# A change to a kernel

A Trainium2 kernel in raw Bass. Each change is traced through the code before it is run; then its result is given, and at the end why.

## The inputs

The reference program's inputs, by name, type and shape:

~~~text
x: float32 [8, 256, 320]
ctx_768: float32 [8, 77, 192]
L0_xattn_Wq: float32 [320, 320]
L0_xattn_Wk: float32 [192, 320]
L0_xattn_Wv: float32 [192, 320]
L0_xattn_Wq_ca: float32 [4, 320]
L0_xattn_Wk_ca: float32 [192, 320]
L0_xattn_Wv_ca: float32 [192, 320]
L0_xattn_Wout: float32 [320, 320]
L0_xattn_b_out: float32 [320]
L1_xattn_Wq: float32 [320, 320]
L1_xattn_Wk: float32 [192, 320]
L1_xattn_Wv: float32 [192, 320]
L1_xattn_Wo: float32 [320, 320]
L1_xattn_bo: float32 [320]
~~~

## The kernel

This version passes the check below. Parts that the changes do not touch are left out, as marked.

~~~python
import concourse.bass as bass
from concourse import mybir
from contextlib import ExitStack
import numpy as np
B, SQ, H = 8, 256, 320
CTX, CAD, T = 77, 192, 4
QT = SQ // 128
CK = CAD // 2
HEADS0, D0, KEYS0 = 8, 40, CTX - T
HEADS1, D1, KEYS1 = 20, 16, CTX
HG0 = [3, 3, 2]
G0 = [h * D0 for h in HG0]
CCOL = HEADS0 * CAD
NC = CCOL // 128
PAIRS = HEADS0 // 2
HT = HEADS0 * T
SCALE0, SCALE1 = float(D0) ** -0.5, float(D1) ** -0.5
# ... lines 18 to 20 left out
KB, XK = 220, HEADS0 * (D0 + 1) + 24
HEADS_OF_TILE = [[0, 2, 4], [1, 3, 5], [6, 7]]
STRIPS1 = [(t, s) for t in range(3) for s in range(4)]
SLOTS, LAST = B + 2, B - 1
# ... lines 25 to 28 left out
SMALL = {"ident": 128, "head0": 3, "head8k": 24, "head8v": 24, "head96": HEADS0, "par": 2, "bias1": 3}
def job_order():
    out = []
    def jobs(batch, name, *idx):
        out.extend((name, i, batch) for i in (idx or (0,)))
    for i in range(SLOTS):
        b, c, d, e = i, i - 1, i - 2, i - 3
        s1, s2, s3, s4 = b < B, 0 <= c < B, 0 <= d < B, 0 <= e < B
        if i == 0:
            jobs(0, "K0", *range(6))
# ... lines 39 to 53 stand in the diff
            jobs(d, "SC1", *range(8))
        if s1:
            jobs(b, "CS", *range(6))
        if s4 and s1:
            jobs(e, "OUT", 1)
# ... lines 59 to 61 left out
        if s3:
            jobs(d, "SC1", 8, 9, 10, 11)
        if d == LAST:
            for k in range(3):
                jobs(d, "DN", k)
                jobs(d, "PVD", k)
            jobs(e, "OUT", 0, 1)
# ... lines 69 to 77 stand in the diff
            jobs(d, "PV1", *(range(3) if s4 else range(1)))
        if s1:
# ... lines 80 to 83 left out
        if s2 and s1:
            jobs(c, "S2")
        if s4 and s1:
            jobs(e, "OUT", 0)
        elif s3 and not s4:
            jobs(d, "PV1", 1, 2)
        if i == 1:
            jobs(0, "K1", *range(6))
        if s2 and s1:
# ... lines 93 to 96 left out
        if s1:
            jobs(b, "SC0", 0, 1, 2, 3)
            jobs(b, "CT", *range(6))
            jobs(b, "PV0", 0, 1)
        if b == LAST:
# ... lines 102 to 115 stand in the diff
    c = {}
    c["ident"] = np.eye(128)
    head0, head8k, head8v = np.zeros((128, 3)), np.zeros((128, 3, 8)), np.zeros((128, 3, 8))
    for r in range(120):
        head0[r, r // D0] = 1
    for g in range(3):
        for r in range(G0[g]):
            head8k[r, g, HO0[g] + r // D0] = 1
            head8v[r, g, HEADS_OF_TILE[g][r % HG0[g]]] = 1
# ... lines 125 to 130 left out
    c["head0"], c["head8k"], c["head8v"], c["head96"], c["par"] = head0, head8k.reshape(128, -1), head8v.reshape(128, -1), head96, par
# ... lines 132 to 142 left out
def xattn_kernel(nc, t):
# ... lines 144 to 146 left out
    with es:
# ... lines 148 to 155 left out
        ident, head0, head8k, head8v, head96, par, bias1 = (small[:, a:a + n] for a, n in zip(o, SMALL.values()))
        head8k, head8v = (m.rearrange("p (g h) -> p g h", g=3) for m in (head8k, head8v))
        sel = sb("sel", [128, 6, KEYS1], bf16)
        expand = sb("expand", [96, 2, SQ])
        wq0hi, wq0lo = (sb(n, [128, 3, WQ0C], f32r) for n in ("wq0hi", "wq0lo"))
# ... lines 161 to 165 left out
        kt0hi = sb("kt0hi", [120, B, 3, KEYS0], f32r)
        kbd0 = sb("kbd0", [120, 2 * KB + 146], f32r)
        k0s = [sb(f"k0s{i}", [128, STACK, KEYS0], f32r) for i in range(2)]
        kp1 = sb("kp1", [128, B, 5 * KEYS1])
        v0 = sb("v0", [KEYS0, B * HEADS0 * 41 + 24])
# ... lines 171 to 173 left out
        xhi, xlo = sb("xhi", [128, 3, SQ], f32r), sb("xlo", [128, 2, SQ], f32r)
        x1hi, x1lo = xhi, xlo
# ... lines 176 to 180 left out
        q0 = sb("q0", [120, 2, 3, SQ], f32r)
        q0hi, q0lo = q0[:, 0, :, :], q0[:, 1, :, :]
# ... lines 183 to 190 left out
        p0 = prob[0:KEYS0, QT * CCOL:QT * CCOL + HEADS0 * SQ].rearrange("p (h q) -> p h q", q=SQ)
        u0, u1, uc = sb("u0", [128, 4, SQ]), sb("u1", [128, 5, SQ]), sb("uc", [128, PAIRS, CAD])
        rb0, rb1, rbc = sb("rb0", [128, 3, SQ]), sb("rb1", [128, 3, SQ]), sb("rbc", [128, PAIRS, CAD])
        den0, rec0 = sb("den0", [128, 16]), sb("rec0", [128, 16])
        den1, rec1 = sb("den1", [128, 40]), sb("rec1", [128, 40])
        denc, recc = sb("denc", [128, 12]), sb("recc", [128, 12])
# ... lines 197 to 205 left out
        wk0, wv0, wk1 = inside(v1, 3 * PAIRS * 128), inside(flat(atu1)), inside(flat(q1), 0, WQ1C)
# ... lines 207 to 215 left out
        k2bd, v2bd = u0, atu0
# ... lines 217 to 225 left out
        k_d, q_d = dram("k0_scratch", (120, 2, B, 3 * KEYS0)), dram("q0_scratch", (120, 2, 3 * SQ))
# ... lines 227 to 246 left out
        q_st, q0s_in, mtc_in = sem("q0_stored"), sem("q0_stack_loaded"), sem("mtc_placed")
        den0_in, den1_in, denc_in = (sem(n) for n in ("den0_gathered", "den1_gathered", "denc_gathered"))
# ... lines 249 to 264 left out
        def drained(eng, name, batch, *idx):
            for i in idx:
                n = JOB[name, i, batch]
                eng.wait_ge(free[n % 8], n // 8 + 1)
# ... lines 269 to 272 left out
        def full_of(name, i, batch):
            return full[JOB[name, i, batch] % 8]
# ... lines 275 to 278 left out
        def _(sp):
# ... lines 280 to 283 left out
            def load_k0s(b):
                sp.dma_start(k0s[b % 2][0:2 * D0, :, :].bitcast(f32).rearrange("p (h g) k -> p h (g k)", g=3),
                             k_d.rearrange("(h d) v b n -> (d v) b h n", d=D0)[:, b]).then_inc(k0s_in[b % 2], 16)
                sp.dma_start(k0s[b % 2][2 * D0:3 * D0, :, :].bitcast(f32).rearrange("p (h g) k -> p h (g k)", g=3),
                             klo_d.rearrange("(h d) b n -> d b h n", d=D0)[:, b]).then_inc(k0s_in[b % 2], 16)
# ... lines 289 to 301 left out
            weight(wv0, "wv0", wv0_in)
# ... lines 303 to 306 left out
            drained(sp, "K0", 0, *range(6))
            for dst, part in ((k_d[:, 0], kt0hi[:, :, :, :].bitcast(f32)), (k_d[:, 1], kt0hi[:, :, :, :].bitcast(f32)), (klo_d, kt0lo)):
                sp.dma_start(dst.rearrange("r b n -> r (b n)"), part.rearrange("p b g k -> p (b g k)")).then_inc(k_st, 16)
            for i in range(SLOTS):
                b, c, d, e = i, i - 1, i - 2, i - 3
                s1, s2, s3, s4 = b < B, 0 <= c < B, 0 <= d < B, 0 <= e < B
# ... lines 313 to 320 left out
                def spread_reciprocals1():
# ... lines 322 to 324 left out
                    heads = r1_d.rearrange("s (j q) -> (s j) q", q=SQ)
                    for k in range(2):
# ... lines 327 to 335 stand in the diff
                def load_v2w(n):
                    sp.dma_start(wo0[96:128, :, 2, :].bitcast(f32), v_d[n]).then_inc(v2w_in, 16)
# ... lines 338 to 344 left out
                                     rc_d[odd].unsqueeze(0).to_broadcast([48, PAIRS * CAD])).then_inc(rbc_in, 16)
                if s2 and s1:
# ... lines 347 to 360 stand in the diff
                    load_k0s(0)
                if s1:
                    sp.wait_ge(q_st, 16 * (b + 1))
                    rows = q_d.rearrange("(h d) v n -> (d v) h n", d=D0)
# ... lines 365 to 375 stand in the diff
                    sp.dma_start(cast[96:97, :].bitcast(f32), mtc[:, :].bitcast(f32)).then_inc(mtc_in, 16)
                if i == 0:
# ... lines 378 to 380 left out
                    sp.dma_start(sel_whole, t["sel"]).then_inc(sel_in, 16)
# ... lines 382 to 390 stand in the diff
                    load_xkeys(b)
                if s3 and d < LAST:
# ... lines 393 to 400 left out
                if s2 and b + 1 < B:
                    drained(sp, "O", c, 0, 1, 2)
                    load_xt(b + 1)
                if i == 0:
                    drained(sp, "V2W", 0, 0, 1)
# ... lines 406 to 408 left out
                    sp.wait_ge(wlo_ready, 2)
# ... lines 410 to 421 stand in the diff
                    store_out(e)
# ... lines 423 to 430 stand in the diff
                    rows = u0_d.rearrange("r (j q) -> (r j) q", q=SQ)
                    for odd in range(2):
                        sp.dma_start(atu0[0:120, odd, :], rows[192 * odd:192 * odd + 120]).then_inc(at0u_in, 16)
                    sp.dma_start(atu0[0:80, 2, :], u0b_d.rearrange("(o r) q -> r o q", o=2)[0:D0]).then_inc(at0u_in, 16)
# ... lines 435 to 438 left out
                    for odd in range(2):
                        sp.dma_start(rb0[0:120, odd, :], r0_d[odd].rearrange("(j q) -> j q", q=SQ)[0:3].unsqueeze(0).to_broadcast([D0, 3, SQ])).then_inc(rb0_in, 16)
                    sp.dma_start(rb0[0:80, 2, :], r0_d[:, 3 * SQ:4 * SQ].unsqueeze(0).to_broadcast([D0, 2, SQ])).then_inc(rb0_in, 16)
# ... lines 442 to 447 left out
        def _(pe):
            mm, tr = nc.tensor.matmul, nc.tensor.transpose
            opened = [0]
            def use(name, i, batch):
                n = JOB[name, i, batch]
                assert n == opened[0], (name, i, batch)
                opened[0] += 1
                if n >= 8:
                    pe.wait_ge(free[n % 8], n // 8)
                return bank[n % 8]
            def products(out, whi, wlo, hi, lo, cols):
                for k in range(2):
                    mm(out, whi[:, k, cols], hi[:, k, :], start=k == 0, stop=False)
                    mm(out, whi[:, k, cols], lo[:, k, :], start=False, stop=False)
                    mm(out, wlo[:, k, cols], hi[:, k, :], start=False, stop=False)
                mm(out, whi[:, 2, cols], hi[:, 2, :], start=False, stop=False)
                return mm(out, wlo[:, 2, cols], hi[:, 2, :], start=False, stop=True)
            def setup_k0():
                pe.wait_ge(wk0_in, 16)
                for i in range(6):
# ... lines 468 to 470 left out
                    ps = use("K0", i, 0)
                    for j in range(2):
                        last = mm(ps[0:G0[g], 0:4 * KEYS0], wk0[:, j, GO0[g]:GO0[g] + G0[g]],
                                  enc[:, j, 4 * half:4 * half + 4, 0:KEYS0], start=j == 0, stop=j == 1)
                    last.then_inc(full_of("K0", i, 0), 1)
            def setup_k1():
                pe.wait_ge(wk1_in, 16)
                for i in range(6):
                    m, half = divmod(i, 2)
                    ps = use("K1", i, 0)
                    for j in range(2):
                        last = mm(ps[:, 0:4 * KEYS1], wk1[:, j, 128 * m:128 * m + 128], enc[:, j, 4 * half:4 * half + 4, :], start=j == 0, stop=j == 1)
                    last.then_inc(full_of("K1", i, 0), 1)
            def setup_v(name, w, keys, first, last_):
                for b in range(first, last_):
                    ps = use(name, b, 0)
                    for j in range(2):
                        last = mm(ps[0:keys, 0:H], enc[:, j, b, 0:keys], w[:, j, :], start=j == 0, stop=j == 1)
                    last.then_inc(full_of(name, b, 0), 1)
            def setup_ca():
                pe.wait_ge(wkca_in, 32)
                for i, w in enumerate((wkca, wvca)):
                    ps = use("CA", i, 0)
                    for g in range(3):
                        for j in range(2):
                            last = mm(ps[0:G0[g], g * B * T:(g + 1) * B * T], w[:, j, GO0[g]:GO0[g] + G0[g]],
                                      enc[:, j, :, KEYS0:CTX], start=j == 0, stop=j == 1)
                    last.then_inc(full_of("CA", i, 0), 1)
            def setup_ca_products():
                pe.wait_ge(wq0t_in, 16)
                drained(pe, "CA", 0, 0, 1)
                for half in range(2):
                    ps = use("WK2", half, 0)
                    for e in range(2):
                        p = 2 * half + e
                        for g in range(3):
                            last = mm(ps[:, e * B * HT:(e + 1) * B * HT], wq0t[0:G0[g], g, p * 128:(p + 1) * 128],
                                      k2bd[0:G0[g], g, :], start=g == 0, stop=g == 2)
                    last.then_inc(full_of("WK2", half, 0), 1)
                pe.wait_ge(wo0_in, 16)
                for half in range(2):
                    ps = use("V2W", half, 0)
                    for g in range(3):
                        last = mm(ps[:, 0:WOC], v2bd[0:G0[g], g, 128 * half:128 * (half + 1)], wo0w[0:G0[g], g, :],
                                  start=g == 0, stop=g == 2)
                    last.then_inc(full_of("V2W", half, 0), 1)
            for i in range(SLOTS):
                b, c, d, f = i, i - 1, i - 2, i - 3
                s1, s2, s3, s4 = b < B, 0 <= c < B, 0 <= d < B, 0 <= f < B
                def layer1_scores(first, last_):
                    jobs = [(use("SC1", j, d), j) + STRIPS1[j] for j in range(first, last_)]
                    heads = 2 if first < 8 else 1
                    for e in range(heads):
                        for ps, j, t_, s in jobs:
                            r = slice(32 * s, 32 * s + 32)
                            mm(ps[0:KEYS1, e * SQ:(e + 1) * SQ], kp1[r, d, (2 * t_ + e) * KEYS1:(2 * t_ + e + 1) * KEYS1], q1[r, t_, :], start=True, stop=False)
                        for ps, j, t_, s in jobs:
                            last = mm(ps[0:KEYS1, e * SQ:(e + 1) * SQ], sel[32 * s:32 * s + 12, 2 * t_ + e, :], mt1[32 * s:32 * s + 12, :],
                                      start=False, stop=True)
                            if e == heads - 1:
                                last.then_inc(full_of("SC1", j, d), 1)
                def ca_maxima(first, last_):
                    for j in range(first, last_):
                        ps = use("CS", j, b)
# ... lines 535 to 537 left out
                        last.then_inc(full_of("CS", j, b), 1)
                def output_projection(k, f):
                    pe.wait_ge(at1hi_ready, f + 1)
                    pe.wait_ge(at1lo_ready, f + 1)
                    ps = use("OUT", k, f)
                    if k == 0:
                        for m in range(2):
                            last = products(ps[:, m * SQ:(m + 1) * SQ], wo1hi, wo1lo, at1hi, at1lo, slice(128 * m, 128 * m + 128))
                    else:
                        last = products(ps[0:64, 0:SQ], wo1hi, wo1lo, at1hi, at1lo, slice(256, 320))
                    last.then_inc(full_of("OUT", k, f), 1)
                def channel_products():
                    pe.wait_ge(hsc_ready, c + 1)
                    if c == 0:
                        drained(pe, "WK2", 0, 0, 1)
                    ps = use("S2", 0, c)
                    for half in range(2):
                        for p in range(PAIRS):
                            last = mm(ps[0:96, half * HT:(half + 1) * HT], uc[:, p, half * 96:(half + 1) * 96], wk2[:, p, c * HT:(c + 1) * HT],
                                      start=p == 0, stop=p == PAIRS - 1)
                    last.then_inc(full_of("S2", 0, c), 1)
                def expansion():
# ... lines 560 to 562 left out
                    ps = use("EX", 0, c)
# ... lines 564 to 566 left out
                    last.then_inc(full_of("EX", 0, c), 1)
                def output_projection_0():
# ... lines 569 to 574 left out
                    outs = [use("O", m, c)[:, 0:SQ] for m in range(3)]
                    for m in range(3):
                        cols = slice(128 * m, 128 * m + 128)
# ... lines 578 to 581 left out
                    drained(pe, "EX", c, 0)
                    for m in range(3):
                        cols = slice(128 * m, 128 * m + 128)
                        mm(outs[m], wo0hi[:, 2, cols], at0hi[:, 2, :], start=False, stop=False)
                        mm(outs[m], wo0hi[:, 2, cols], at0lo[:, 2, :], start=False, stop=False)
                        mm(outs[m], wo0lo[:, 2, cols], at0hi[:, 2, :], start=False, stop=True).then_inc(full_of("O", m, c), 1)
                if d == LAST - 1:
# ... lines 589 to 595 stand in the diff
                    pe.wait_ge(wlo_ready, 1)
                if s1:
                    pe.wait_ge(xhi_ready, b + 1)
                    pe.wait_ge(xlo_ready, b + 1)
                    ps = use("Q", 0, b)
# ... lines 601 to 606 stand in the diff
                    for q in range(QT):
                        last = tr(ps[:, q * 128:(q + 1) * 128], negm1[:, q, :], ident[:, :])
# ... lines 609 to 620 stand in the diff
                if s3:
                    drained(pe, "M1", d, 0)
# ... lines 623 to 626 left out
                def last_values(k):
                    drained(pe, "SC1", d, *range(4 * k, 4 * k + 4))
                    if k == 0:
                        pe.wait_ge(vz_ready, 1)
                    for name in ("DN", "PVD"):
                        ps = use(name, k, d)
# ... lines 633 to 637 left out
                        last.then_inc(full_of(name, k, d), 1)
                if s1:
                    pe.wait_ge(cast_ready, b + 1)
                    drained(pe, "Q", b, 1)
                    pe.wait_ge(g_copied, b + 1)
                    ca_maxima(0, 6)
                if s4 and s1:
                    output_projection(1, f)
# ... lines 646 to 648 left out
                if s3:
                    layer1_scores(8, 12)
                if d == LAST:
                    for k in range(3):
                        last_values(k)
                    for k in range(2):
                        output_projection(k, f)
                if s1:
                    pe.wait_ge(q0hi_ready, b + 1)
                    pe.wait_ge(kbd0_ready, b + 1)
                    for j in range(3):
                        ps = use("SM", j, b)
                        for q, g in (((j, 0), (j, 1)) if j < 2 else ((0, 2), (1, 2))):
                            n, k = (KB, KB * g) if j < 2 else (146, 146 * q)
# ... lines 663 to 671 stand in the diff
                    drained(pe, "SC1", d, *range((9, 11, 12)[k]))
                    ps = use("PV1", k, d)
# ... lines 674 to 678 left out
                    last.then_inc(full_of("PV1", k, d), 1)
                if s3 and d < LAST:
                    layer1_values(0)
                    if s4:
                        layer1_values(1)
                        layer1_values(2)
                if s1:
                    drained(pe, "SM", b, 0, 1, 2)
                    drained(pe, "CS", b, *range(6))
                    if b == 0:
                        pe.wait_ge(small_in, 16)
                    ps = use("M0", 0, b)
                    for q in range(QT):
                        tr(ps[0:STACK, q * 128:(q + 1) * 128], negm0[:, q, :, :].rearrange("p h g -> p (h g)"), ident[:, :])
                    tr(ps[0:NC, SQ:SQ + 128], negmc[:, :], ident[:, :]).then_inc(full_of("M0", 0, b), 1)
                if i == 0:
                    setup_ca_products()
                if s2 and s1:
                    channel_products()
                if s4 and s1:
                    output_projection(0, f)
                elif s3 and not s4:
# ... lines 701 to 704 left out
                if s2 and s1:
                    expansion()
                    output_projection_0()
                if d == LAST:
                    outs = [(use("OUL", m, d)[0:r, 0:SQ], slice(128 * m, 128 * m + r)) for m, r in enumerate((128, 128, 64))]
# ... lines 710 to 717 left out
                    for m, (out, cols) in enumerate(outs):
                        mm(out, wo1hi[:, 2, cols], lasthi[:, 2, :], start=False, stop=False)
                        mm(out, wo1lo[:, 2, cols], lasthi[:, 2, :], start=False, stop=True).then_inc(full_of("OUL", m, d), 1)
                if s1:
                    pe.wait_ge(q0s_in, 48 * (b + 1))
                    pe.wait_ge(k0s_in[b % 2], 32 * (b // 2 + 1))
                    for j in range(4):
                        ps = use("SC0", j, b)
                        for e in range(2):
                            g, h = divmod(2 * j + e, 3)
                            last = mm(ps[0:KEYS0, e * SQ:(e + 1) * SQ], k0s[b % 2][0:121, 3 * h + g, :], q0s[:, 3 * h + g, :], start=True, stop=True)
                        last.then_inc(full_of("SC0", j, b), 1)
                    pe.wait_ge(mtc_in, 16 * (b + 1))
                    for k in range(3):
                        for q in range(QT):
                            ps = use("CT", 2 * k + q, b)
                            mm(ps[:, :], gst[:, q * 128:(q + 1) * 128], cast[:, k * 512:(k + 1) * 512], start=True, stop=True)\
                                .then_inc(full_of("CT", 2 * k + q, b), 1)
                    for k in range(2):
                        drained(pe, "SC0", b, 2 * k, 2 * k + 1)
                        if b == k == 0:
                            drained(pe, "V0", 0, *range(B))
                            pe.wait_ge(pool_init, 1)
                        ps = use("PV0", k, b)
# ... lines 742 to 746 left out
                        last.then_inc(full_of("PV0", k, b), 1)
                def channel_values(j):
                    drained(pe, "CT", b, *(range(4), range(4, 6))[j])
                    ps = use("CU", j, b)
                    for e in range(2):
                        for k in range(QT):
                            for odd in range(2):
                                h = 4 * j + 2 * e + odd
                                last = mm(ps[64 * odd:64 * odd + 64, e * CAD:(e + 1) * CAD], xkeys[:, k, (D0 + 1) * h:(D0 + 1) * h + 64],
                                          pc[:, k, h * CAD:(h + 1) * CAD], start=k == 0, stop=k == QT - 1)
                    last.then_inc(full_of("CU", j, b), 1)
# ... lines 758 to 761 left out
                if s2:
                    pe.wait_ge(x1lo_ready, c + 1)
                    ps = use("Q1", 0, c)
                    for m in range(2):
                        last = products(ps[:, m * SQ:(m + 1) * SQ], wq1hi, wq1lo, x1hi, x1lo, slice(128 * m, 128 * m + 128))
# ... lines 767 to 775 stand in the diff
                    drained(pe, "Q1", c, 0, 1)
                    if c == 0:
                        drained(pe, "K1", 0, *range(6))
                    for q in range(QT):
                        banks = [use("SM1", 4 * q + s, c) for s in range(4)]
                        for t_, s in STRIPS1:
                            r = slice(32 * s, 32 * s + 32)
                            n = 2 * KEYS1 if t_ < 2 else KEYS1
                            last = mm(banks[s][:, t_ * 154:t_ * 154 + n], q1[r, t_, q * 128:(q + 1) * 128], kp1[r, c, 2 * t_ * KEYS1:2 * t_ * KEYS1 + n], start=True, stop=True)
                            if t_ == 2:
# ... lines 786 to 791 stand in the diff
                return nc.scalar.activation(out, in_, ACT.Copy)
            def split_x(b):
                act.wait_ge(xt_in, 16 * (b + 1))
                copy(flat(xhi), flat(xt[b % 2])).then_inc(xhi_ready, 1)
# ... lines 796 to 801 left out
            split_x(0)
            act.wait_ge(wq0_in, 16)
            copy(flat(wq0hi), wq0w.rearrange("p g n -> p (g n)")).then_inc(whi_ready, 1)
            act.wait_ge(dve_init, 1)
            for i in range(6):
                half, g = divmod(i, 3)
                is_full(act, "K0", i, 0)
                copy(kt0hi[0:G0[g], 4 * half:4 * half + 4, g, :], ps_of("K0", i, 0)[0:G0[g], 0:4 * KEYS0].rearrange("p (b k) -> p b k", b=4))\
                    .then_inc(khi_ready, 1)
            for i in range(SLOTS):
                b, c, d, f = i, i - 1, i - 2, i - 3
                s1, s2, s3, s4 = b < B, 0 <= c < B, 0 <= d < B, 0 <= f < B
                if s1:
                    is_full(act, "Q", 0, b)
                    copy(q0hi[0:120, 0:2, :].rearrange("p g q -> p (g q)"), ps_of("Q", 0, b)[0:120, :]).then_inc(q0hi_ready, 1)
                    is_full(act, "Q", 1, b)
                    ps = ps_of("Q", 1, b)
# ... lines 819 to 822 left out
                if i == 0:
                    act.wait_ge(wo0_in, 16)
                    copy(wo0hi, wo0w).then_inc(whi_ready, 1)
                    for k in range(B):
                        is_full(act, "V0", k, 0)
                        copy(v0[:, 328 * k:328 * k + 328].rearrange("p (h d) -> p h d", d=41)[:, :, 0:D0],
                             ps_of("V0", k, 0)[0:KEYS0, 0:H].rearrange("p (h d) -> p h d", d=D0)).then_inc(free_of("V0", k, 0), 1)
# ... lines 830 to 833 left out
                    split_x(1)
# ... lines 835 to 837 left out
                if i == 1:
                    for k in range(B):
                        is_full(act, "V1", k, 0)
                        copy(v1[0:KEYS1, 340 * k:340 * k + 340].rearrange("p (h d) -> p h d", d=17)[:, :, 0:D1],
                             ps_of("V1", k, 0)[0:KEYS1, 0:H].rearrange("p (h d) -> p h d", d=D1)).then_inc(free_of("V1", k, 0), 1)
# ... lines 843 to 846 left out
                def exp2():
                    drained(act, "S2", c, 0)
                    nc.scalar.activation(e2[:, :, :], sh2[:, :, :], ACT.Exp, scale=SCALE0).then_inc(e2_ready, 1)
                if s2 and not s1:
                    copy_rows()
                    exp2()
                if s3:
# ... lines 854 to 859 stand in the diff
                    copy(u1[:, 2 * k:2 * k + n, :].rearrange("p a q -> p (a q)"), ps_of("PV1", k, d)[:, 0:n * SQ]).then_inc(free_of("PV1", k, d), 1)
                if s3 and d < LAST:
                    if d:
                        act.wait_ge(u1_st, 64 * d)
                        act.wait_ge(den1_in, 16 * d)
                    copy_values(0)
# ... lines 866 to 871 stand in the diff
                        copy(lasthi[:, k, :], whole[:, k, :]).then_inc(lasthi_ready, 1)
                if s2 and s1:
                    exp2()
# ... lines 875 to 880 stand in the diff
                        act.wait_ge(wlo_ready, 1)
                    for j in range(4):
                        is_full(act, "SC0", j, b)
                        nc.scalar.activation(p0[:, 2 * j:2 * j + 2, :].rearrange("p h q -> p (h q)"), ps_of("SC0", j, b)[0:KEYS0, :], ACT.Exp, scale=SCALE0)\
                            .then_inc(free_of("SC0", j, b), 1)
                if s1:
# ... lines 887 to 894 left out
                    if b:
                        act.wait_ge(u0_st, 32 * b)
                        act.wait_ge(den0_in, 16 * b)
                    for k in range(2):
# ... lines 899 to 908 stand in the diff
                if s2:
# ... lines 910 to 913 left out
                if i and b + 1 < B:
                    split_x(b + 1)
                if b < LAST:
                    if c >= 0:
                        drained(act, "S2", c, 0)
# ... lines 919 to 927 left out
        def _(dve):
# ... lines 929 to 944 left out
            tt(flat(wq0lo), wq0w.rearrange("p g n -> p (g n)"), flat(wq0hi).bitcast(f32), ALU.subtract).then_inc(wlo_ready, 1)
            for i in range(6):
                half, g = divmod(i, 3)
                dve.wait_ge(khi_ready, i + 1)
                tt(kt0lo[0:G0[g], 4 * half:4 * half + 4, g, :], ps_of("K0", i, 0)[0:G0[g], 0:4 * KEYS0].rearrange("p (b k) -> p b k", b=4),
                   kt0hi[0:G0[g], 4 * half:4 * half + 4, g, :].bitcast(f32), ALU.subtract).then_inc(free_of("K0", i, 0), 1)
            def mask_ca(i, mask, dst):
                is_full(dve, "CA", i, 0)
                for g in range(3):
                    r = G0[g]
                    last = tt(dst[0:r, g, :].rearrange("p (b h t) -> p b h t", b=B, h=HEADS0),
                              ps_of("CA", i, 0)[0:r, g * B * T:(g + 1) * B * T].rearrange("p (b t) -> p b t", t=T).unsqueeze(2).to_broadcast([r, B, HEADS0, T]),
                              mask[0:r, g, :].unsqueeze(1).unsqueeze(3).to_broadcast([r, B, HEADS0, T]), ALU.mult)
                last.then_inc(free_of("CA", i, 0), 1)
            for i in range(SLOTS):
                b, c, d, f = i, i - 1, i - 2, i - 3
                s1, s2, s3, s4 = b < B, 0 <= c < B, 0 <= d < B, 0 <= f < B
# ... lines 962 to 966 left out
                def layer1_maxima(q):
                    for s in range(4):
                        is_full(dve, "SM1", 4 * q + s, c)
                        reduce_max_neg(negm1[:, q, 32 * s:32 * s + 5], ps_of("SM1", 4 * q + s, c)[:, 0:5 * KEYS1].rearrange("p (h k) -> p h k", k=KEYS1))\
                            .then_inc(free_of("SM1", 4 * q + s, c), 1)
                def layer1_out(k, f):
                    drained(dve, "O", f, 0, 1, 2)
                    is_full(dve, "OUT", k, f)
                    for m in (0, 1) if k == 0 else (2,):
                        r = 128 if m < 2 else 64
                        last = nc.vector.scalar_tensor_tensor(out=x1[f % 3][0:r, m, :], in0=ps_of("OUT", k, f)[0:r, (m % 2) * SQ:(m % 2 + 1) * SQ],
                                                              scalar=bias1[0:r, m:m + 1], in1=x1[f % 3][0:r, m, :], op0=ALU.add, op1=ALU.add)
                    last.then_inc(free_of("OUT", k, f), 1)
# ... lines 980 to 984 left out
                def channel_reciprocals(n):
                    dve.wait_ge(denc_in, 16 * (n + 1))
                    nc.vector.reciprocal(recc[:, :], denc[:, :]).then_inc(recc_ready, 1)
                def layer1_reciprocals():
                    dve.wait_ge(den1_in, 16 * (d + 1))
                    nc.vector.reciprocal(rec1[:, :], den1[:, :]).then_inc(rec1_ready, 1)
                def layer1_rows(n):
                    dve.wait_ge(at1u_in, 48 * (n + 1))
                    dve.wait_ge(rb1_in, 64 * (n + 1))
                    tt(flat(atu1), flat(atu1), flat(rb1), ALU.mult).then_inc(at1_step, 1)
                    dve.wait_ge(at1_step, n + 1)
                    cp(flat(at1hi), flat(atu1)).then_inc(at1hi_ready, 1)
# ... lines 997 to 1018 stand in the diff
                    ca_maxima(*range(6))
                if s4 and s1:
                    layer1_out(1, f)
                if s1:
                    for j in range(3):
                        is_full(dve, "SM", j, b)
                        ps = ps_of("SM", j, b)
                        if j < 2:
                            dst = negm0[:, j, :, 0:2].rearrange("p h g -> p g h")
                            src = ps[:, 0:2 * KB].rearrange("p (g k) -> p g k", g=2)[:, :, 0:219].rearrange("p g (h k) -> p g h k", k=KEYS0)
                        else:
                            dst = negm0[:, :, 0:2, 2]
                            src = ps[:, 0:292].rearrange("p (q h k) -> p q h k", q=2, k=KEYS0)
                        reduce_max_neg(dst, src).then_inc(free_of("SM", j, b), 1)
                if i == 1:
                    layer0_rows()
                if s2 and s1:
                    dve.wait_ge(rbc_in, 32 * (c + 1))
                    tt(flat(uc), flat(uc), flat(rbc), ALU.mult).then_inc(hsc_ready, 1)
                if i == 0:
                    mask_ca(0, head8k, k2bd)
                    mask_ca(1, head8v, v2bd)
                if s1:
                    is_full(dve, "M0", 0, b)
                    cp(mtc[:, :], ps_of("M0", 0, b)[0:NC, SQ:SQ + 128])
                    cp(mt0[:, :], ps_of("M0", 0, b)[0:STACK, 0:SQ]).then_inc(free_of("M0", 0, b), 1)
                if s2:
                    is_full(dve, "S2", 0, c)
                    s2t = ps_of("S2", 0, c)[0:96, 0:2 * HT].rearrange("p (h t) -> p h t", t=T)
                    nc.vector.reduce_max(mx2[:, :], s2t, AX).then_inc(soft2, 1)
# ... lines 1049 to 1054 stand in the diff
                    nc.vector.reduce_sum(sum2[:, :], e2[:, :, :], AX).then_inc(soft2, 1)
                    dve.wait_ge(soft2, 3 * c + 2)
# ... lines 1057 to 1059 left out
                if s4 and s1:
                    layer1_out(0, f)
# ... lines 1062 to 1077 left out
                if s2:
# ... lines 1079 to 1083 left out
                if s3 and s1:
                    layer1_reciprocals()
                if s2:
# ... lines 1087 to 1091 left out
                    drained(dve, "O", c, 0, 1, 2)
# ... lines 1093 to 1097 left out
                if s3 and s1:
# ... lines 1099 to 1105 stand in the diff
                        nc.vector.reciprocal(rden[:, k, :], ps_of("DN", k, d)[:, 0:SQ]).then_inc(free_of("DN", k, d), 1)
                        drained(dve, "DN", d, k)
                        is_full(dve, "PVD", k, d)
                        tt(whole[:, k, :], ps_of("PVD", k, d)[:, 0:SQ], rden[:, k, :], ALU.mult).then_inc(free_of("PVD", k, d), 1)
                if d == LAST:
                    layer1_out(0, f)
                    layer1_out(1, f)
                    drained(dve, "O", d, 0, 1, 2)
                    for m, r in enumerate((128, 128, 64)):
# ... lines 1115 to 1124 stand in the diff
                    cp(mrnd[:, :, :, :], strips[:, :, :, 0:6]).then_inc(m_rounded, 1)
                    dve.wait_ge(m_rounded, c + 1)
                    tt(strips[:, :, :, 6:12], strips[:, :, :, 0:6], mrnd[:, :, :, :], ALU.subtract).then_inc(m_split, 1)
        @block.gpsimd
        def _(pool):
# ... lines 1130 to 1132 left out
            def split_x(b):
                pool.wait_ge(xhi_ready, b + 1)
                tt(flat(xlo), flat(xt[b % 2])[:, 0:2 * SQ], flat(xhi)[:, 0:2 * SQ].bitcast(f32), ALU.subtract).then_inc(xlo_step, 1)
                pool.wait_ge(xlo_step, b + 1)
                tt(xhi[64:128, 2, :], xt[b % 2][64:128, 2, :], xhi[64:128, 2, :].bitcast(f32), ALU.subtract).then_inc(xlo_ready, 1)
                pool.wait_ge(xlo_ready, b + 1)
# ... lines 1139 to 1141 left out
            def build_kbd0(b):
                for g in range(3):
                    r, h = G0[g], HG0[g]
                    last = tt(kbd0[0:r, KB * g:KB * g + h * KEYS0].rearrange("p (h k) -> p h k", k=KEYS0),
                              kt0hi[0:r, b, g, :].bitcast(f32).unsqueeze(1).to_broadcast([r, h, KEYS0]),
                              head0[0:r, 0:h].unsqueeze(2).to_broadcast([r, h, KEYS0]), ALU.mult)
# ... lines 1148 to 1152 left out
            split_x(0)
# ... lines 1154 to 1164 left out
            for i in range(SLOTS):
                c, f = i - 1, i - 3
                b, d, s2 = i, i - 2, 0 <= c < B
                if i == 1:
                    drained(pool, "WK2", 0, 0, 1)
# ... lines 1170 to 1184 left out
                if i == B:
                    is_full(pool, "CU", 0, LAST)
                    is_full(pool, "CU", 1, LAST)
                    drained(pool, "V1", 0, *range(B))
# ... lines 1189 to 1193 left out
                    for j in range(2):
                        last = nc.gpsimd.tensor_copy(vz.rearrange("p (a n) -> p a n", n=64)[:, :, 48 * j:48 * j + D1], vb[:, :, j, 0:D1])
                    last.then_inc(vz_ready, 1)
                    pool.wait_ge(rbc_in, 32 * (c + 1))
                    tt(flat(uc), flat(uc), flat(rbc), ALU.mult).then_inc(hsc_ready, 1)
                if s2:
# ... lines 1200 to 1205 left out
                if i == 0:
                    split_x(1)
                if s2:
# ... lines 1209 to 1211 left out
                    tt(x1hi[64:128, 2, :], x1[c % 3][64:128, 2, :], x1hi[64:128, 2, :].bitcast(f32), ALU.subtract).then_inc(x1lo_ready, 1)
                    pool.wait_ge(x1lo_ready, c + 1)
# ... lines 1214 to 1227 stand in the diff
    from concourse.bass_utils import run_bass_kernel_spmd
    a = {k: np.asarray(v) for k, v in inputs.items()}
# ... lines 1230 to 1239 left out
    for h in range(HEADS0):
        wca[h * D0:(h + 1) * D0, h, :] = a["L0_xattn_Wq_ca"].T[h * D0:(h + 1) * D0]
    wq0t[:, :, :, 0:D0] = a["L0_xattn_Wq"].T.reshape(H, PAIRS, 2, D0)
    wq0 = np.concatenate([a["L0_xattn_Wq"], np.zeros((H, CA_ROW - G0[2]), np.float32), wca.reshape(H, HT)], axis=1)
    rows0 = np.array([h * D0 + d for heads in HEADS_OF_TILE for d in range(D0) for h in heads])
    wide = np.concatenate([np.arange(H), np.arange(256, H)])
    strips = np.zeros((2, max(H, CAD), WQ1C), np.float32)
    for w, name in zip(strips, ("L1_xattn_Wq", "L1_xattn_Wk")):
        n = len(a[name])
        w[0:n, 0:256] = a[name][:, 0:256]
        w[0:n, 256:].reshape(n, 4, 2, D1)[:, :, 0] = a[name][:, 256:].reshape(n, 4, D1)
# ... lines 1251 to 1256 left out
    xheads = xkeys[..., 0:HEADS0 * (D0 + 1)].reshape(B, 128, QT, HEADS0, D0 + 1)
    xheads[..., 0:D0] = x.reshape(B, QT, 128, HEADS0, D0).transpose(0, 2, 1, 3, 4)
    xheads[..., D0] = 1
    xkeys[..., 0:HEADS0 * (D0 + 1)] = xheads.reshape(B, 128, QT, -1)
    arrays = {
        "xt": np.stack([tiles(xt[b], [128, 128, 64], True) for b in range(B)]), "xkeys": xkeys.reshape(B, 128, -1),
        "enc": ctx.transpose(2, 0, 1).reshape(CAD, B * CTX),
        "ca": np.broadcast_to(ctx[:, KEYS0:, :].transpose(1, 0, 2), (3, HEADS0, T, B, CAD)).reshape(3 * HT, B * CAD),
        "wk0": a["L0_xattn_Wk"], "wv0": a["L0_xattn_Wv"], "wkca": a["L0_xattn_Wk_ca"], "wvca": a["L0_xattn_Wv_ca"][:, rows0],
# ... lines 1266 to 1282 left out
~~~

## The check

Each version is built for the chip and then run in the instruction-level simulator with its race detector on. The run must end, and the outputs must be finite and agree with the reference within bounds. A version can fail by a data race, a semaphore race, a deadlock, NaN or inf, wrong values, a read of memory that it has not written, or a refusal by the build. The simulator fills memory that was never written with NaN and refuses most reads of bytes that still belong to an earlier tile. The race detector takes semaphore waits and drains, with what follows from them, as order. Queue order serves between TensorE's matmuls and transposes, except in the row-tile case below; on another engine it does not order a compute instruction's write after an earlier compute instruction's read, whatever the distance. It also counts as data races, when nothing orders them, two engines on one PSUM bank and 32-partition quadrant, reads included; two matmuls from different row tiles of one tiling mode into one bank and quadrant; and two Pool instructions in which different Q7 cores both read or both write the same 16 partitions, the cores being counted from each operand's start partition. A wait on an engine's compute instruction covers its earlier compute instructions. Most reads of SBUF or PSUM bytes last written under another tensor's name are refused, padding included.

## Change 1, to the kernel above

~~~diff
--- before.py
+++ after.py
@@ -39,15 +39,14 @@
         if d == LAST - 1:
             jobs(e, "OUT", 0)
         if s1:
-            jobs(b, "Q", 0)
+            jobs(b, "Q", 0, 1)
         if s3:
             jobs(d, "M1")
         if s2 and not s1:
             jobs(c, "S2")
-        if s1:
-            jobs(b, "Q", 1)
         if i == 0:
             jobs(0, "V0", 0, 1, 2)
+            jobs(0, "CA", 0, 1)
         if i == 1:
             jobs(0, "V1", 0, 1, 2, 3)
         if s3:
@@ -69,9 +68,7 @@
         if s1:
             jobs(b, "SM", 0, 1, 2)
         if i == 0:
-            jobs(0, "V0", 3)
-            jobs(0, "CA", 0, 1)
-            jobs(0, "V0", *range(4, B))
+            jobs(0, "V0", *range(3, B))
         if i == 1:
             jobs(0, "V1", 4, 5, 6, 7)
         if s3 and d < LAST:
@@ -102,14 +99,14 @@
             jobs(b, "CU", 0, 1)
         if s2:
             jobs(c, "Q1", 0, 1)
-        if b == LAST:
-            jobs(d, "OUT", 1)
-        elif s1:
+        if b < LAST:
             jobs(b, "CU", 0)
         if s2:
             jobs(c, "SM1", *range(8))
         if b < LAST:
             jobs(b, "CU", 1)
+        if b == LAST:
+            jobs(d, "OUT", 1)
     return {j: n for n, j in enumerate(out)}
 JOB = job_order()
 def constants():
@@ -327,9 +324,6 @@
                         sp.dma_start(rb1[:, k, :], heads[8 * k:8 * k + 8].unsqueeze(1).to_broadcast([8, D1, SQ])).then_inc(rb1_in, 16)
                     for odd in range(2):
                         sp.dma_start(rb1[64 * odd:64 * odd + 64, 2, :], heads[16:20].unsqueeze(1).to_broadcast([4, D1, SQ])).then_inc(rb1_in, 16)
-                def gather_channel(n):
-                    drained(sp, "CU", n, 0, 1)
-                    sp.dma_start(denc[:, :], uc[D0:128:64, :, :]).then_inc(denc_in, 16)
                 def store_out(n):
                     drained(sp, *(("OUT", n, 0, 1) if n < LAST else ("OUL", n, 0, 1, 2)))
                     sp.dma_start(t["out"][n], x1[n % 3]).then_inc(out_st, 16)
@@ -347,14 +341,12 @@
                     if c == 0:
                         sp.wait_ge(v2w_st, 32)
                     load_v2w(c)
-                    if c:
-                        gather_channel(c)
-                if s1:
-                    drained(sp, "Q", b, 0, 1)
-                    sp.dma_start(q_d.rearrange("r v n -> r (v n)"), q0[:, :, :, :].bitcast(f32).rearrange("p v g q -> p (v g q)")).then_inc(q_st, 16)
                 if s2 and s1:
                     store_channel_reciprocals(c)
                     spread_channel_reciprocals(c)
+                if s1:
+                    drained(sp, "Q", b, 0, 1)
+                    sp.dma_start(q_d.rearrange("r v n -> r (v n)"), q0[:, :, :, :].bitcast(f32).rearrange("p v g q -> p (v g q)")).then_inc(q_st, 16)
                 if i == 0:
                     sp.wait_ge(dve_init, 1)
                     sp.wait_ge(k_st, 48)
@@ -365,11 +357,6 @@
                     sp.dma_start(q0s[0:2 * D0, :, :].bitcast(f32).rearrange("p (h g) q -> p h (g q)", g=3), rows).then_inc(q0s_in, 16)
                     rows = q_d[:, 0].rearrange("(h d) n -> d h n", d=D0)
                     sp.dma_start(q0s[2 * D0:3 * D0, :, :].bitcast(f32).rearrange("p (h g) q -> p h (g q)", g=3), rows).then_inc(q0s_in, 16)
-                def gather_layer1():
-                    drained(sp, "PV1", d, 0, 1, 2)
-                    sp.dma_start(den1[:, :], u1[D1:128:32, :, :]).then_inc(den1_in, 16)
-                if s4 and d < LAST:
-                    gather_layer1()
                 if s1:
                     drained(sp, "M0", b, 0)
                     sp.dma_start(q0s[120:121, :, :].bitcast(f32), mt0[:, :].bitcast(f32)).then_inc(q0s_in, 16)
@@ -382,9 +369,8 @@
                     weight(wk1, "wk1", wk1_in)
                     sp.dma_start(wq1w, t["wq1"]).then_inc(wq1_in, 16)
                     sp.dma_start(flat(expand), t["expand"]).then_inc(expand_in, 16)
-                if s3 and not s4:
-                    gather_layer1()
                 if s3 and d < LAST:
+                    drained(sp, "PV1", d, 0, 1, 2)
                     for s in range(4):
                         sp.dma_start(u1_d[s].rearrange("j d q -> d j q"), u1[32 * s:32 * s + D1, :, :]).then_inc(u1_st, 16)
                 if s1 and b:
@@ -410,12 +396,10 @@
                     sp.dma_start(wo1w, t["wo1"]).then_inc(wo1_in, 16)
                 if s1:
                     drained(sp, "PV0", b, 0, 1)
-                    sp.dma_start(den0[:, :], u0[D0:128:64, :, :]).then_inc(den0_in, 16)
                     sp.dma_start(u0_d, u0[:, 0:3, :].rearrange("p j q -> p (j q)")).then_inc(u0_st, 16)
                     sp.dma_start(u0b_d, u0[:, 3, :]).then_inc(u0_st, 16)
                     if b == LAST:
                         load_v2w(b)
-                        gather_channel(b)
                 if b + 1 < B:
                     load_k0s(b + 1)
                 if s4 and b != LAST:
@@ -423,8 +407,6 @@
                 if s1:
                     sp.wait_ge(rec0_ready, b + 1)
                     sp.dma_start(r0_d.rearrange("e n -> (e n)").rearrange("(p n) -> p n", p=128), rec0[:, :]).then_inc(rec0_st, 16)
-                    if b == 0:
-                        gather_channel(0)
                     sp.wait_ge(u0_st, 32 * (b + 1))
                     if b:
                         sp.wait_ge(at0lo_ready, b)
@@ -589,7 +571,7 @@
                     output_projection(0, f)
                 if i == 0:
                     pe.wait_ge(ones_ready, 1)
-                    for _ in range(5):
+                    for _ in range(4):
                         mm(bank[7][:, 0:SQ], flat(rbc)[:, 0:128], flat(rbc)[:, 0:SQ], start=True, stop=True)
                     setup_k0()
                     pe.wait_ge(whi_ready, 1)
@@ -601,6 +583,8 @@
                     for g in range(2):
                         last = products(ps[0:120, g * SQ:(g + 1) * SQ], wq0hi, wq0lo, xhi, xlo, slice(GO0[g], GO0[g] + 120))
                     last.then_inc(full_of("Q", 0, b), 1)
+                    ps = use("Q", 1, b)
+                    products(ps[:, 0:SQ], wq0hi, wq0lo, xhi, xlo, slice(240, 368)).then_inc(full_of("Q", 1, b), 1)
                 if s3:
                     pe.wait_ge(m_split, d + 1)
                     ps = use("M1", 0, d)
@@ -609,12 +593,10 @@
                     last.then_inc(full_of("M1", 0, d), 1)
                 if s2 and not s1:
                     channel_products()
-                if s1:
-                    ps = use("Q", 1, b)
-                    products(ps[:, 0:SQ], wq0hi, wq0lo, xhi, xlo, slice(240, 368)).then_inc(full_of("Q", 1, b), 1)
                 if i == 0:
                     pe.wait_ge(wv0_in, 16)
                     setup_v("V0", wv0, KEYS0, 0, 3)
+                    setup_ca()
                 if i == 1:
                     pe.wait_ge(wv1_in, 16)
                     setup_v("V1", wv1, KEYS1, 0, 4)
@@ -663,9 +645,7 @@
                             last = mm(ps[:, k:k + n], q0hi[0:G0[g], g, q * 128:(q + 1) * 128], kbd0[0:G0[g], KB * g:KB * g + n], start=True, stop=True)
                         last.then_inc(full_of("SM", j, b), 1)
                 if i == 0:
-                    setup_v("V0", wv0, KEYS0, 3, 4)
-                    setup_ca()
-                    setup_v("V0", wv0, KEYS0, 4, B)
+                    setup_v("V0", wv0, KEYS0, 3, B)
                 if i == 1:
                     setup_v("V1", wv1, KEYS1, 4, B)
                 def layer1_values(k):
@@ -767,9 +747,7 @@
                     last.then_inc(full_of("Q1", 0, c), 1)
                     ps = use("Q1", 1, c)
                     products(ps[:, 0:SQ], wq1hi, wq1lo, x1hi, x1lo, slice(256, 384)).then_inc(full_of("Q1", 1, c), 1)
-                if b == LAST:
-                    output_projection(1, d)
-                elif s1:
+                if b < LAST:
                     pe.wait_ge(xkeys_in, 16 * (b + 1))
                     channel_values(0)
                 if s2:
@@ -786,6 +764,8 @@
                                 last.then_inc(full_of("SM1", 4 * q + s, c), 1)
                 if b < LAST:
                     channel_values(1)
+                if b == LAST:
+                    output_projection(1, d)
         @block.scalar
         def _(act):
             def copy(out, in_):
@@ -854,6 +834,9 @@
                     layer1_exp(d)
                 if s2 and s1:
                     copy_rows()
+                def gather_layer1():
+                    drained(act, "PV1", d, 0, 1, 2)
+                    act.dma_start(den1[:, :], u1[D1:128:32, :, :]).then_inc(den1_in, 16)
                 def copy_values(k):
                     n = 2 if k < 2 else 1
                     is_full(act, "PV1", k, d)
@@ -866,6 +849,7 @@
                     if s4:
                         copy_values(1)
                         copy_values(2)
+                        gather_layer1()
                 if d == LAST:
                     for k in range(3):
                         drained(act, "PVD", d, k)
@@ -875,6 +859,7 @@
                 if s3 and not s4:
                     copy_values(1)
                     copy_values(2)
+                    gather_layer1()
                 if s1:
                     if i == 0:
                         act.wait_ge(k_st, 48)
@@ -899,10 +884,14 @@
                         is_full(act, "PV0", k, b)
                         copy(u0[:, 2 * k:2 * k + 2, :].rearrange("p a q -> p (a q)"), ps_of("PV0", k, b)[:, :]).then_inc(free_of("PV0", k, b), 1)
                     channel_exp(2)
+                    drained(act, "PV0", b, 0, 1)
+                    act.dma_start(den0[:, :], u0[D0:128:64, :, :]).then_inc(den0_in, 16)
                 def copy_channel():
                     for j in range(2):
                         is_full(act, "CU", j, b)
                         copy(uc[:, 2 * j:2 * j + 2, :].rearrange("p a c -> p (a c)"), ps_of("CU", j, b)[:, 0:2 * CAD]).then_inc(free_of("CU", j, b), 1)
+                    drained(act, "CU", b, 0, 1)
+                    act.dma_start(denc[:, :], uc[D0:128:64, :, :]).then_inc(denc_in, 16)
                 if b == LAST:
                     drained(act, "S2", c, 0)
                     copy_channel()
@@ -997,22 +986,25 @@
                 def layer0_reciprocals():
                     dve.wait_ge(den0_in, 16 * (b + 1))
                     nc.vector.reciprocal(rec0[:, :], den0[:, :]).then_inc(rec0_ready, 1)
-                if s3:
+                def copy_negated_maxima():
                     is_full(dve, "M1", 0, d)
                     cp(mt1[:, :], ps_of("M1", 0, d)[:, 0:SQ]).then_inc(free_of("M1", 0, d), 1)
-                if d == LAST:
-                    layer1_rows(f)
+                if s2 and s1:
+                    channel_reciprocals(c)
                 if s1:
                     dve.wait_ge(q0hi_ready, b + 1)
                     tt(q0lo[0:120, 0:2, :].rearrange("p g q -> p (g q)"), ps_of("Q", 0, b)[0:120, :],
                        q0hi[0:120, 0:2, :].bitcast(f32).rearrange("p g q -> p (g q)"), ALU.subtract).then_inc(free_of("Q", 0, b), 1)
+                if s3:
+                    copy_negated_maxima()
+                if d == LAST:
+                    layer1_rows(f)
+                if s1:
                     ps = ps_of("Q", 1, b)
                     dve.wait_ge(g_hi, b + 1)
                     tt(gst[HT:2 * HT, :], ps[CA_ROW:CA_ROW + HT, 0:SQ], gst[0:HT, :].bitcast(f32), ALU.subtract)
                     dve.wait_ge(q0hi2_ready, b + 1)
                     tt(q0lo[0:G0[2], 2, :], ps[0:G0[2], 0:SQ], q0hi[0:G0[2], 2, :].bitcast(f32), ALU.subtract).then_inc(free_of("Q", 1, b), 1)
-                if s2 and s1:
-                    channel_reciprocals(c)
                 if i > 1 and s2:
                     layer0_rows()
                 if s1:
@@ -1049,6 +1041,7 @@
                     dve.wait_ge(soft2, 3 * c + 1)
                     tt(sh2[:, :, :], s2t, mx2[:, :].unsqueeze(2).to_broadcast([96, 2 * HEADS0, T]), ALU.subtract).then_inc(free_of("S2", 0, c), 1)
                 if d == LAST - 1:
+                    layer1_out(1, f)
                     layer1_out(0, f)
                 if s2:
                     dve.wait_ge(e2_ready, c + 1)
@@ -1099,7 +1092,6 @@
                     layer1_rows(d)
                 if b == LAST:
                     channel_reciprocals(b)
-                    layer1_out(1, d)
                 if d == LAST:
                     for k in range(3):
                         is_full(dve, "DN", k, d)
@@ -1115,10 +1107,11 @@
                         is_full(dve, "OUL", m, d)
                         nc.vector.scalar_tensor_tensor(out=x1[d % 3][0:r, m, :], in0=ps_of("OUL", m, d)[0:r, 0:SQ], scalar=bias1[0:r, m:m + 1],
                                                        in1=x1[d % 3][0:r, m, :], op0=ALU.add, op1=ALU.add).then_inc(free_of("OUL", m, d), 1)
+                if s2:
+                    layer1_maxima(0)
                 if b < LAST:
                     layer0_reciprocals()
                 if s2:
-                    layer1_maxima(0)
                     layer1_maxima(1)
                     drained(dve, "SM1", c, *range(8))
                     strips = negm1[:, :, :].rearrange("p q (s k) -> p q s k", s=4)
@@ -1214,14 +1207,14 @@
                 if b + 1 < B:
                     is_full(pool, "CT", 5, b)
                     build_cast(b + 1)
+                if i and b + 1 < B:
+                    split_x(b + 1)
                 if 0 <= d < LAST:
                     pool.wait_ge(at1hi_ready, d + 1)
                     tt(flat(at1lo), flat(atu1)[:, 0:2 * SQ], flat(at1hi)[:, 0:2 * SQ].bitcast(f32), ALU.subtract).then_inc(at1lo_step, 1)
                     pool.wait_ge(at1lo_step, d + 1)
                     tt(at1hi[64:128, 2, :], atu1[64:128, 2, :], at1hi[64:128, 2, :].bitcast(f32), ALU.subtract).then_inc(at1lo_ready, 1)
                     pool.wait_ge(at1lo_ready, d + 1)
-                if i and b + 1 < B:
-                    split_x(b + 1)
 _OUT = (B, 128, 3, SQ)
 def kernel(**inputs):
     import concourse.bacc as bacc
~~~

### Trace

1. Hunks, in order.
- `job_order`: Q 0,1 adjacent; CA 0,1 after V0 0..2; V0 3..7 together; OUT 1 of batch 5 moves behind SM1 at b == LAST. This touches the banks and the `free`/`full` counts.
- SP: the denc, den1 and den0 gathers are removed. `store_channel_reciprocals` goes ahead of the q store, and `drained(sp, "PV1", ...)` goes before the u1 stores.
- PE: 4 warm-up matmuls; Q 1, `setup_ca()`, V0 and `output_projection(1, d)` are moved.
- Act: gathers of den1, den0 and denc are issued here after `drained`.
- DVE: `channel_reciprocals(c)` first; M1 copy after q0lo; `layer1_out(1, f)` at d == LAST-1; `layer1_maxima(0)` ahead of `layer0_reciprocals()`.
- Pool: `split_x(b + 1)` ahead of the at1lo work.

2. Does PE open jobs in table order? `use` asserts `n == opened[0]`.
- In trip 0 the table gives K0 0..5 = 0..5, Q = 6,7, V0 0..2 = 8,9,10, CA = 11,12, CS 0..5 = 13..18, SM = 19,20,21, V0 3..7 = 22..26, M0 = 27.
- The branches for M1, S2, SC1, V1 and OUT need s2, s3, s4 or i == 1, so they are empty here.
- PE has Q 0, Q 1, V0 0..2, `setup_ca()`, `ca_maxima(0, 6)`, the SM loop, `setup_v(..., 3, B)`, M0. The orders agree.
- At i = 7 both end CU 0,1, Q1, SM1, OUT 1. They agree again, so no assertion fires.

3. Bank turnover in trip 0, since CA moved. `use` does `pe.wait_ge(free[n % 8], n // 8)`.
- CA 0 is n = 11, bank 3; it needs free[3] >= 1, given by K0 3 (DVE's kt0lo subtract before the loop).
- CA 1 is n = 12, bank 4; it needs K0 4, also given.
- CS 0..2 (13, 14, 15) sit on banks 5, 6, 7 after K0 5, Q 0 and Q 1. DVE's q0lo lines free Q 0 and Q 1 before its CS work.
- CS 3..5 (16, 17, 18) sit on banks 0, 1, 2 after V0 0..2, which Act frees.

4. SM 0 is n = 19, bank 3, so PE waits for free[3] >= 2. The second increment of free[3] belongs to job 11, CA 0. Who gives it?
- `mask_ca` ends with `last.then_inc(free_of("CA", i, 0), 1)`.
- Its printed calls stand in DVE's `if i == 0:` block as `mask_ca(0, head8k, k2bd)` and `mask_ca(1, head8v, v2bd)`.
- That block comes after `for j in range(3): is_full(dve, "SM", j, b)`, and the diff does not move it.
- DVE at i = 0 therefore waits at `is_full(dve, "SM", 0, 0)` before it reaches `mask_ca(0, ...)`.
- PE is in `use("SM", 0, 0)`, before the SM matmuls whose last one increments `full_of("SM", 0, 0)`.
- PE waits for DVE's mask of CA 0, and DVE waits for PE's SM 0. This is a cycle.

5. Can left-out lines break the cycle?
- Job lines 59 to 61 lie between CS and SC1. A further trip-0 job there would itself become job 19 on bank 3 and block PE before SM just the same.
- CA 0 to SM 0 is CA 1, CS 0..5, SM 0: exactly 8 jobs, one full turn of the banks.
- A second release of CA 0 elsewhere would make free[3] count one too many, and `mask_ca` already supplies the one release that the scheme counts.

6. Did the earlier order avoid this? There it was V0 0..2 = 8..10, CS = 11..16, SM = 17..19, V0 3 = 20, CA = 21,22, V0 4..7 = 23..26, M0 = 27. CA followed SM on PE, as DVE's masks follow its SM reductions. CA's banks 5 and 6 came round again only at 29 and 30, after M0. The moved `setup_ca()` loses that property.

7. Remaining places: the Act gathers.
- denc: `drained(act, "CU", b, 0, 1)` waits on the increments attached to the uc copies. Overwriting denc while `channel_reciprocals` of the previous batch still reads it is closed by `drained(act, "S2", c, 0)`, because DVE takes that reciprocal earlier than its S2 subtract.
- den0: the DVE read of the previous batch precedes DVE's freeing of SM in the current one, and PE has passed `drained(pe, "SM", b, 0, 1, 2)` before PV0 becomes full.
- den1: Act's `is_full(act, "Q", 0, b)` follows PE's wait on SM1 1 of the previous trip (8 jobs before), which DVE frees after `layer1_reciprocals()`.
- The Trainium skill's DMA page says that plain copies may be issued from ACT as HWDGE, so the issuing engine is legal.

8. Removed SP wait `drained(sp, "CU", n, 0, 1)`: does `load_xkeys(b)` still follow PE's reads of xkeys? SP now calls `store_channel_reciprocals(c)` first, whose body is left out. If it waits for `recc_ready`, the chain through denc_in and Act's CU drain orders the load. That line is not printed, so the point stays open and does not carry the verdict.

9. OUT 1 of batch 5: PE opens it last at i = 7, and DVE takes it at i = 8 in `layer1_out(1, f)`. Its bank comes round at SC1 4 of trip 8. DVE before that needs M1 and S2, both opened earlier on PE than SC1, so no cycle shows there. The at1hi overwrite for batch 6 comes at i = 9, after DVE's `layer1_out(0, f)`.

10. Pool: `split_x(b + 1)` directly after `build_cast` already happened at i = 1, where d < 0. Act's split does not need this trip's at1lo, and at i = 7 no `split_x` is due. No second cycle appears here.

11. Weighing: the cycle in step 4 depends on no timing. It lies in trip 0, ahead of every place in steps 7 to 10. PE stops at SM 0 on free[3] with value 1 where 2 is wanted, and DVE stops on SM 0's full count. SP, Act and Pool then starve. The forecast is a deadlock.

Verdict before the run: it deadlocks (chance of passing: 2 in 100).

### Result

The version deadlocked.

~~~text
DeadlockException: Deadlock detected!
simulate(): machine quiescent with 67 timeline(s) still parked — deadlock:
  core 0 I-3863: parked on SemWait { wait: SyncWait { sync_type: semaphore, id: 106, ant_name: Some("bank6_full"), wait_mode: sem_ge_imm, wait_value: Some(3), wait_reg: None }, receive_overhead_ns: 8 }
  core 0 I-4657: parked on SemWait { wait: SyncWait { sync_type: semaphore, id: 103, ant_name: Some("bank3_full"), wait_mode: sem_ge_imm, wait_value: Some(3), wait_reg: None }, receive_overhead_ns: 7 }
[cut]
~~~

## Trying a fix

Step 4 found it: `bank3_full` at 3 is DVE's wait for SM 0, job 19; `bank6_full` at 3 is Act's for V0 3, job 22. The message is cut. DVE has to run both `mask_ca` calls before its SM loop, which keeps `setup_ca()` in its new place.

~~~diff
--- before.py
+++ after.py
@@ -1012,4 +1012,8 @@
                 if s4 and s1:
                     layer1_out(1, f)
+                if i == 0:
+                    dve.wait_ge(small_in, 16)
+                    mask_ca(0, head8k, k2bd)
+                    mask_ca(1, head8v, v2bd)
                 if s1:
                     for j in range(3):
@@ -1028,7 +1032,4 @@
                     dve.wait_ge(rbc_in, 32 * (c + 1))
                     tt(flat(uc), flat(uc), flat(rbc), ALU.mult).then_inc(hsc_ready, 1)
-                if i == 0:
-                    mask_ca(0, head8k, k2bd)
-                    mask_ca(1, head8v, v2bd)
                 if s1:
                     is_full(dve, "M0", 0, b)
~~~

CA 0 and CA 1 are filled before CS, so the masks need nothing later, and they free banks 3 and 4 for SM 0 and SM 1. Every bank keeps its count of increments. The earlier masks may have leaned on SM for the arrival of `small`, hence the wait on `small_in`. The risks are an earlier use of the memory under `u0` or `atu0` in left-out lines, and a race among the moved gathers or `load_xkeys`, which the deadlock hid. Chance of passing: 66 in 100.

The patched version passed the check.

The run confirms that freeing CA 0 and CA 1 before SM 0 removes the deadlock, and that no race lay behind it; the patched version was not run on a chip. The patch cures the fault and keeps the change whole. The added `dve.wait_ge(small_in, 16)` rests on a guess at left-out lines; it may be spare order. No other printed place needs mending.

## Why change 1 failed

The deciding rule comes from the code: a bank is reopened only after its last reader has freed it, so that reader must not first wait for the job that reopens it. Before the change CA was 21, 22, behind SM on PE as on DVE, and its banks returned only at 29 and 30. The same semaphores would hang a chip (not run); the hang guide in the Trainium skill names unsatisfiable waits as a cause.

The trace in hindsight. The forecast of a deadlock was right. Step 4 decided it, with the turn of exactly 8 jobs counted in step 5, and both hold. Step 7's argument for den1 is incomplete: at i = 8 there is no Q job, and there the order comes from DVE freeing M1, which PE awaits before SC1 and so before PV1. Step 8 is wrong to leave its point open on the body of `store_channel_reciprocals`, because printed lines close it. SP passes `drained(sp, "Q", b, 0, 1)` before `load_xkeys(b)`; DVE frees Q only after PE has filled it, and PE issues Q of batch b after the CU matmuls of batch c, which read xkeys. The patched version keeps that order and the moved gathers and passes, so for the simulator steps 7 to 10 hide no second fault.

To carry over. When a producer's jobs move earlier in a rotating bank order, find the job that reopens each bank 8 places later, and check that the engine freeing the moved job does so before it waits for that later one, or for anything that comes only after it.
